# Im2col layout moved off TensorE: phase-split copies plus SBUF-to-SBUF DMAs replace the two transposes, with a re-indexed Toeplitz weight, reversed block order and a re-ordered setup phase

A Trainium2 kernel in raw Bass, reviewed for correctness before it was run.

## The reference

~~~python
import numpy as np
import jax
import jax.numpy as jnp
def _softmax(x, axis=-1):
    return jax.nn.softmax(x, axis=axis)
def _gelu(x):
    return jax.nn.gelu(x, approximate=True)
def _silu(x):
    return jax.nn.silu(x)
def _sigmoid(x):
    return jax.nn.sigmoid(x)
def _layernorm(x, axis=-1, eps=1e-05):
    m = jnp.mean(x, axis=axis, keepdims=True)
    v = jnp.var(x, axis=axis, keepdims=True)
    return (x - m) / jnp.sqrt(v + eps)
def _scatter_add(tgt, idx, src, axis=0):
    return tgt.at[idx].add(src)
def _segment_sum(src, seg, n):
    return jax.ops.segment_sum(src, seg, n)
kernel_name = 'mk_adaln_ffn_d1_seqx_r4_aed725'
def setup_inputs(seed: int=0):
    np.random.seed(seed)
    _w = jnp.asarray
    def _rec_inputs():
        import jax
        import jax.numpy as jnp
        _rk = jax.random.key(seed)
        x = -0.000125 + 0.9999 * jax.random.normal(jax.random.fold_in(_rk, 1), (32, 64, 1024), jnp.float32)
        _lenS = 64 - jax.random.randint(jax.random.fold_in(_rk, 7), (32,), 0, max(1, 64 // 4) + 1, jnp.int32)
        _lenS2 = 64 - jax.random.randint(jax.random.fold_in(_rk, 8), (32,), 0, max(1, 64 // 4) + 1, jnp.int32)
        cond_128 = 0.0061147 + 1.02565 * jax.random.normal(jax.random.fold_in(_rk, 11), (32, 128), jnp.float32)
        fside_S_0 = -0.022604 + 0.987366 * jax.random.normal(jax.random.fold_in(_rk, 12), (64,), jnp.float32)
        return (x, cond_128, fside_S_0)
    x, cond_128, fside_S_0 = _rec_inputs()
    def _L0_cond_setup():
        import jax, jax.numpy as jnp
        import numpy as np
        from jax import lax
        N, C_IN, L = (32, 64, 1024)
        C_OUT, K, GROUPS = (64, 9, 4)
        C_DIM, PAD, STRIDE = (128, 4, 1)
        key = jax.random.key(seed)
        k1, k2, k3, k4, k5 = jax.random.split(key, 5)
        x = jax.random.normal(k1, (N, C_IN, L), dtype=jnp.float32)
        c = jax.random.normal(k2, (N, C_DIM), dtype=jnp.float32)
        weight = jax.random.normal(k3, (C_OUT, C_IN // GROUPS, K), dtype=jnp.float32)
        c_weight = jax.random.normal(k4, (C_OUT, C_DIM), dtype=jnp.float32)
        bias = jax.random.normal(k5, (C_OUT,), dtype=jnp.float32)
        return {'x': x, 'c': c, 'weight': weight, 'c_weight': c_weight, 'bias': bias}
    _L0_cond_all = _L0_cond_setup()
    _L0_cond_in = {k: v for k, v in _L0_cond_all.items() if k in ('weight', 'c_weight')}
    del _L0_cond_all
    def _L0_ffn_setup():
        import jax, jax.numpy as jnp
        import numpy as np
        import math
        IN_DIM = 1024
        FEATURES = 1024
        BATCH, SEQ = (8, 512)
        key = jax.random.key(seed)
        kx, kk = jax.random.split(key)
        x = jax.random.normal(kx, (BATCH, SEQ, IN_DIM), dtype=jnp.float32)
        kernel = jax.random.randint(kk, (IN_DIM, FEATURES), 0, 2) > 0
        scale = jnp.asarray(1.0 / math.sqrt(IN_DIM), dtype=jnp.float32)
        return {'x': x, 'kernel': kernel, 'scale': scale}
    _L0_ffn_all = _L0_ffn_setup()
    _L0_ffn_in = {k: v for k, v in _L0_ffn_all.items() if k in ('kernel', 'scale')}
    del _L0_ffn_all
    return {'x': x, 'cond_128': cond_128, 'fside_S_0': fside_S_0, 'L0_cond_weight': _L0_cond_in['weight'], 'L0_cond_c_weight': _L0_cond_in['c_weight'], 'L0_ffn_kernel': _L0_ffn_in['kernel'], 'L0_ffn_scale': _L0_ffn_in['scale']}
def reference(x, cond_128, fside_S_0, L0_cond_weight, L0_cond_c_weight, L0_ffn_kernel, L0_ffn_scale):
    import jax
    import jax.numpy as jnp
    def _L0_cond_ref(x, c, weight, c_weight, bias):
        import jax, jax.numpy as jnp
        import numpy as np
        from jax import lax
        N, C_IN, L = (32, 64, 1024)
        C_OUT, K, GROUPS = (64, 9, 4)
        C_DIM, PAD, STRIDE = (128, 4, 1)
        out = lax.conv_general_dilated(x, weight, window_strides=(STRIDE,), padding=[(PAD, PAD)], dimension_numbers=('NCH', 'OIH', 'NCH'), feature_group_count=GROUPS)
        ctx = jnp.einsum('nd,od->no', c, c_weight)
        out = out + ctx[:, :, None] + bias[None, :, None]
        return out
    def _L0_ffn_ref(x, kernel, scale):
        import jax, jax.numpy as jnp
        import numpy as np
        import math
        IN_DIM = 1024
        FEATURES = 1024
        BATCH, SEQ = (8, 512)
        w = kernel.astype(x.dtype) * 2.0 - 1.0
        return scale * jnp.einsum('bsi,if->bsf', x, w)
    x = x + _L0_ffn_ref(_L0_cond_ref(x, cond_128, L0_cond_weight, L0_cond_c_weight, fside_S_0), L0_ffn_kernel, L0_ffn_scale)
    return x
_drawn_inputs = setup_inputs
def setup_inputs(seed=0):
    import zlib
    import numpy as np
    out = dict(_drawn_inputs(seed))
    spreads = {}
    factors = {}
    for name, (base, spread) in spreads.items():
        noise = np.random.default_rng([zlib.crc32(name.encode()), seed]).standard_normal(out[name].shape)
        drawn = base * np.exp(spread * noise) if base else spread * noise
        out[name] = jnp.asarray(drawn.astype(out[name].dtype))
    for name, factor in factors.items():
        out[name] = (out[name] * factor).astype(out[name].dtype)
    return out
~~~

## The kernel before

This version passed the check below.

~~~python
import concourse.bass as bass
from concourse import mybir
from contextlib import ExitStack
F32 = mybir.dt.float32
F32R = mybir.dt.float32r
ALU = mybir.AluOpType
ACT = mybir.ActivationFunctionType
P = 128
N, C, L = 32, 64, 1024
TAPS, PAD, GROUPS = 9, 4, 4
CG = C // GROUPS
B = P // CG
M = L // B
PAIRS = N * C // P
NG = 2 * GROUPS
HALF = NG // 2
D = 128
BANK = 512
FH = L // BANK
KP = TAPS + 2 * (B - 1)
def conv_product_kernel(nc, x, cond, bias, weight, c_weight, w_bool, scale, out):
    x_pairs = x.rearrange("(j a) c l -> j (a c) l", a=2)
    out_pairs = out.rearrange("(j a) c l -> j (a c) l", a=2)
    ctx = ExitStack()
    with ctx:
        def sb(name, shape, dt=F32):
            return ctx.enter_context(nc.sbuf_tensor(name, shape, dt))
        def ps(name, shape):
            return ctx.enter_context(nc.psum_tensor(name, shape, F32))
        def sem(name):
            return ctx.enter_context(nc.semaphore(name))
        ident = sb("ident", [P, P])
        ones = sb("ones", [P, P], F32R)
        w_bytes = sb("w_bytes", [P, B, L], mybir.dt.uint8)
        w_sign = sb("w_sign", [P, B, L], F32R)
        w_colsum = sb("w_colsum", [P, L])
        taps_nat = sb("taps_nat", [C, CG, TAPS])
        taps_pad = sb("taps_pad", [C, KP, CG])
        toeplitz = sb("toeplitz", [P, 2, GROUPS, B, CG])
        cond_nat = sb("cond_nat", [N, D])
        cw_nat = sb("cw_nat", [C, D])
        cond_t = sb("cond_t", [D, N])
        cw_t = sb("cw_t", [D, 2, C])
        bias_col = sb("bias_col", [P, 1])
        scale_col = sb("scale_col", [P, 1])
        shift = sb("shift", [P, PAIRS])
        tail_nat = sb("tail_nat", [P, CG, PAD])
        tail_blk = sb("tail_blk", [P, B, CG])
        tail_t = sb("tail_t", [P, N * GROUPS])
        x_nat = [sb(f"x_nat{s}", [P, PAD + L]) for s in range(2)]
        x_blk = [sb(f"x_blk{s}", [P, NG, B, CG]) for s in range(2)]
        x_tr = [sb(f"x_tr{s}", [P, NG, M + 1]) for s in range(2)]
        y_hi = [sb(f"y_hi{s}", [P, B, NG, CG], F32R) for s in range(2)]
        y_lo = [sb(f"y_lo{s}", [P, B, NG, CG], F32R) for s in range(2)]
        result = sb("result", [P, PAIRS, L])
        ps_t1 = ps("ps_t1", [P, B, P])
        ps_t2 = ps("ps_t2", [P, NG, M])
        ps_conv = ps("ps_conv", [P, NG, B, CG])
        ps_out = ps("ps_out", [P, FH, BANK])
        ps_toep = ps_conv[:, :, :, :].rearrange("r a b c -> r (a b c)").rearrange(
            "r (s p g o) -> r s p g o", s=2, p=B, g=GROUPS)
        ps_cond = ps_out[:, 0, 0:N]
        ps_cw = ps_out[:, 0, N:N + C]
        ps_tail = ps_out[:, 0, P:P + N * GROUPS]
        ps_ctx = ps_out[:, 1, 0:N]
        taps_in, w_in, small_in, col_in, tail_in = map(
            sem, ("taps_in", "w_in", "small_in", "col_in", "tail_in"))
        x_in = [sem(f"x_in{s}") for s in range(2)]
        ident_zero, ident_ok, taps_zero, taps_ok, ones_ok, pads_ok, tail_ok = map(
            sem, ("ident_zero", "ident_ok", "taps_zero", "taps_ok", "ones_ok", "pads_ok", "tail_ok"))
        toep_done, toep_ok, small_done, small_ok, ctx_done, shift_ok = map(
            sem, ("toep_done", "toep_ok", "small_done", "small_ok", "ctx_done", "shift_ok"))
        w_ok_act, w_ok_dve, colsum_done, colsum_ok = map(
            sem, ("w_ok_act", "w_ok_dve", "colsum_done", "colsum_ok"))
        t1_done, t2_done, conv_done, out_done = map(sem, ("t1_done", "t2_done", "conv_done", "out_done"))
        blk_ok, tr_ok, edge_ok, hi_ok, lo_ok = map(sem, ("blk_ok", "tr_ok", "edge_ok", "hi_ok", "lo_ok"))
        residual_ok, result_ok, stored = map(sem, ("residual_ok", "result_ok", "stored"))
        block = ctx.enter_context(nc.Block())
        FIRST, LAST = 1, PAIRS - 4
        def steps(eng, step):
            for i in range(-3, FIRST):
                step(i, i % 2)
            with eng.Fori(0, (LAST + 1 - FIRST) // 2) as t:
                for u in range(2):
                    step(2 * t + (FIRST + u), (FIRST + u) % 2)
            for i in range(LAST + 1, PAIRS):
                step(i, i % 2)
        def runs(j):
            return not isinstance(j, int) or 0 <= j < PAIRS
        def at(i, n):
            return isinstance(i, int) and i == n
        def reused(j):
            return not isinstance(j, int) or j >= 2
        def x_count(j, slot):
            return 16 * (j // 2 + 1) if isinstance(j, int) else 8 * (j - slot) + 16
        def row(ap, j):
            return ap[j] if isinstance(j, int) else ap[bass.ds(j, 1)].rearrange("a p l -> (a p) l")
        def line(tile, j, lo=0, hi=L):
            if isinstance(j, int):
                return tile[:, j, lo:hi]
            return tile[:, bass.ds(j, 1), lo:hi].rearrange("p a l -> p (a l)")
        @block.sync
        def _(sp):
            sp.dma_start(taps_nat[:, :, :], weight).then_inc(taps_in, 16)
            def load(j, slot):
                if reused(j):
                    sp.wait_ge(residual_ok, j - 1)
                sp.dma_start(x_nat[slot][:, PAD:PAD + L], row(x_pairs, j)).then_inc(x_in[slot], 16)
            def step(i, par):
                if runs(i + 3):
                    load(i + 3, 1 - par)
                if at(i, -3):
                    sp.dma_start(w_bytes[:, :, :], w_bool.rearrange("(m p) f -> m p f", p=B)).then_inc(w_in, 16)
                if at(i, PAIRS - 1):
                    for f in range(FH):
                        half = slice(f * BANK, (f + 1) * BANK)
                        sp.wait_ge(result_ok, FH * i + f + 1)
                        sp.dma_start(out_pairs[i][:, half], result[:, i, half]).then_inc(stored, 16)
                elif runs(i):
                    sp.wait_ge(result_ok, FH * i + FH)
                    sp.dma_start(row(out_pairs, i), line(result, i)).then_inc(stored, 16)
            steps(sp, step)
            sp.wait_ge(stored, 16 * (PAIRS + 1))
        @block.gpsimd
        def _(pool):
            nc.gpsimd.memset(ident[:, :], 0.0).then_inc(ident_zero, 1)
            pool.wait_ge(ident_zero, 1)
            nc.gpsimd.affine_select(out=ident[:, :], in_=ident[:, :], compare_op=ALU.not_equal, fill=1.0,
                                    base=0, pattern=[[-1, P]], channel_multiplier=1).then_inc(ident_ok, 1)
            nc.gpsimd.memset(ones[:, :].bitcast(F32), 1.0).then_inc(ones_ok, 1)
            pool.dma_start(tail_nat[:, :, :],
                           x.rearrange("n (g c) l -> (n g) c l", g=GROUPS)[:, :, L - PAD:L]).then_inc(tail_in, 16)
            nc.gpsimd.memset(tail_blk[:, PAD:B, :], 0.0).then_inc(tail_ok, 1)
            pool.wait_ge(tail_in, 16)
            nc.gpsimd.tensor_copy(tail_blk[:, 0:PAD, :].rearrange("r q c -> r c q"),
                                  tail_nat[:, :, :]).then_inc(tail_ok, 1)
        @block.scalar
        def _(act):
            act.dma_start(cond_nat[:, :], cond).then_inc(small_in, 16)
            act.dma_start(cw_nat[:, :], c_weight).then_inc(small_in, 16)
            act.dma_start(bias_col[0:C, :], bias).then_inc(col_in, 16)
            act.dma_start(bias_col[C:P, :], bias).then_inc(col_in, 16)
            act.dma_start(scale_col[:, :], scale.to_broadcast([P, 1])).then_inc(col_in, 16)
            for s in range(2):
                act.wait_ge(toep_done, s + 1)
                nc.scalar.copy(toeplitz[:, s].rearrange("r g p o -> r p g o"), ps_toep[:, s]).then_inc(toep_ok, 1)
            def blocks_out(j, slot):
                for h in range(2):
                    act.wait_ge(t1_done, 2 * j + h + 1)
                    if reused(j) and h == 0:
                        act.wait_ge(t2_done, 2 * j - 2)
                    q = slice(h * B // 2, (h + 1) * B // 2)
                    nc.scalar.copy(x_blk[slot][:, :, q, :].rearrange("m a q c -> m q a c"),
                                   ps_t1[:, q, :].rearrange("m q (a c) -> m q a c", c=CG)).then_inc(blk_ok, 1)
            def transposed_out(j, slot):
                for h in range(2):
                    act.wait_ge(t2_done, 2 * j + h + 1)
                    if reused(j) and h == 0:
                        act.wait_ge(conv_done, 2 * j - 2)
                    a = slice(h * HALF, (h + 1) * HALF)
                    nc.scalar.copy(x_tr[slot][:, a, 0:M], ps_t2[:, a, :]).then_inc(tr_ok, 1)
            def high_part(j, slot):
                for h in range(2):
                    act.wait_ge(conv_done, 2 * j + h + 1)
                    if reused(j) and h == 0:
                        act.wait_ge(out_done, FH * (j - 1))
                    a = slice(h * HALF, (h + 1) * HALF)
                    nc.scalar.copy(y_hi[slot][:, :, a, :].rearrange("m p a o -> m a p o"),
                                   ps_conv[:, a, :, :]).then_inc(hi_ok, 1)
            def step(i, par):
                if runs(i + 2):
                    blocks_out(i + 2, par)
                if runs(i + 1):
                    high_part(i + 1, 1 - par)
                if runs(i + 2):
                    transposed_out(i + 2, par)
                if at(i, -2):
                    act.wait_ge(w_in, 16)
                    nc.scalar.activation(w_sign[:, B // 2:B, :], w_bytes[:, B // 2:B, :], ACT.Copy,
                                         bias=-1.0, scale=2.0).then_inc(w_ok_act, 1)
            steps(act, step)
        @block.vector
        def _(dve):
            nc.vector.memset(taps_pad[:, :, :], 0.0).then_inc(taps_zero, 1)
            dve.wait_ge(taps_zero, 1)
            dve.wait_ge(taps_in, 16)
            nc.vector.tensor_copy(taps_pad[:, B - 1:B - 1 + TAPS, :].rearrange("o k c -> o c k"),
                                  taps_nat[:, :, :]).then_inc(taps_ok, 1)
            for s in range(2):
                nc.vector.memset(x_nat[s][:, 0:PAD], 0.0).then_inc(pads_ok, 1)
            dve.wait_ge(small_done, 1)
            nc.vector.tensor_copy(cond_t[:, :], ps_cond)
            for s in range(2):
                nc.vector.tensor_copy(cw_t[:, s, :], ps_cw)
            nc.vector.tensor_copy(tail_t[:, :], ps_tail).then_inc(small_ok, 1)
            dve.wait_ge(w_in, 16)
            for q in range(B // 2):
                last = nc.vector.tensor_scalar(w_sign[:, q, :], w_bytes[:, q, :], 2.0, -1.0, ALU.mult, ALU.add)
            last.then_inc(w_ok_dve, 1)
            dve.wait_ge(ctx_done, 1)
            dve.wait_ge(col_in, 48)
            for s in range(2):
                h = slice(s * C, (s + 1) * C)
                nc.vector.tensor_scalar(shift[h, :], ps_ctx[h].rearrange("r (j a) -> r a j", a=2)[:, s, :],
                                        bias_col[h, :], None, ALU.add).then_inc(shift_ok, 1)
            def edge(j, slot):
                if reused(j):
                    dve.wait_ge(conv_done, 2 * j - 2)
                a = slice(j * NG, (j + 1) * NG) if isinstance(j, int) else bass.ds(j * NG, NG)
                nc.vector.tensor_copy(x_tr[slot][:, :, M], tail_t[:, a]).then_inc(edge_ok, 1)
            def low_part(j, slot):
                for h in range(2):
                    dve.wait_ge(hi_ok, 2 * j + h + 1)
                    a = slice(h * HALF, (h + 1) * HALF)
                    nc.vector.tensor_tensor(y_lo[slot][:, :, a, :].rearrange("m p a o -> m a p o"),
                                            ps_conv[:, a, :, :],
                                            y_hi[slot][:, :, a, :].bitcast(F32).rearrange("m p a o -> m a p o"),
                                            ALU.subtract).then_inc(lo_ok, 1)
            def finish(i, f):
                dve.wait_ge(out_done, FH * i + f + 1)
                dve.wait_ge(residual_ok, i + 1)
                half = line(result, i, f * BANK, (f + 1) * BANK)
                nc.vector.scalar_tensor_tensor(half, ps_out[:, f, :], scale_col[:, :], half,
                                               ALU.mult, ALU.add).then_inc(result_ok, 1)
            def residual(j, slot):
                dve.wait_ge(t1_done, 2 * j + 2)
                nc.vector.scalar_tensor_tensor(line(result, j), w_colsum[:, :], shift_of(j),
                                               x_nat[slot][:, PAD:PAD + L],
                                               ALU.mult, ALU.add).then_inc(residual_ok, 1)
            def shift_of(j):
                return shift[:, j:j + 1] if isinstance(j, int) else shift[:, bass.ds(j, 1)]
            def colsum_out():
                for f in range(FH):
                    dve.wait_ge(colsum_done, f + 1)
                    last = nc.vector.tensor_scalar(w_colsum[:, f * BANK:(f + 1) * BANK], ps_out[:, f, :],
                                                   scale_col[:, :], None, ALU.mult)
                    last.then_inc(colsum_ok, 1)
                dve.wait_ge(colsum_ok, FH)
                dve.wait_ge(shift_ok, 2)
            def step(i, par):
                if at(i, -3):
                    colsum_out()
                if at(i, -3) or at(i, -2):
                    edge(i + 3, 1 - par)
                if runs(i):
                    finish(i, 0)
                if runs(i + 1):
                    low_part(i + 1, 1 - par)
                if runs(i):
                    finish(i, 1)
                if runs(i + 3):
                    residual(i + 3, 1 - par)
                    if not (at(i, -3) or at(i, -2)):
                        edge(i + 3, 1 - par)
            steps(dve, step)
        @block.tensor
        def _(pe):
            pe.wait_ge(ident_ok, 1)
            pe.wait_ge(taps_ok, 1)
            for s in range(2):
                for p in range(B):
                    k = (B - 1) - p + B * s
                    last = nc.tensor.transpose(ps_toep[:, s, p].rearrange("r g o -> r (g o)"),
                                               taps_pad[:, k:k + B, :].rearrange("o k c -> o (k c)"),
                                               ident[0:C, 0:C])
                last.then_inc(toep_done, 1)
            def transpose_1(j, slot):
                pe.wait_ge(x_in[slot], x_count(j, slot))
                blocks = x_nat[slot][:, 0:B * M].rearrange("r (m q) -> r q m", q=B)
                for h in range(2):
                    if not at(j, 0):
                        pe.wait_ge(blk_ok, 2 * j - 1 + h)
                    for q in range(h * B // 2, (h + 1) * B // 2):
                        last = nc.tensor.transpose(ps_t1[:, q, :], blocks[:, q, :], ident[:, :])
                    last.then_inc(t1_done, 1)
            def transpose_2(j, slot):
                for h in range(2):
                    if h == 0:
                        pe.wait_ge(blk_ok, 2 * j + 2)
                    if not at(j, 0):
                        pe.wait_ge(tr_ok, 2 * j - 1 + h)
                    for a in range(h * HALF, (h + 1) * HALF):
                        last = nc.tensor.transpose(ps_t2[:, a, :],
                                                   x_blk[slot][:, a].rearrange("m q c -> m (q c)"), ident[:, :])
                    last.then_inc(t2_done, 1)
            def conv(j, slot):
                for h in range(2):
                    pe.wait_ge(tr_ok, 2 * j + h + 1)
                    if h == 0:
                        pe.wait_ge(edge_ok, j + 1)
                    if not at(j, 0):
                        pe.wait_ge(lo_ok, 2 * j - 1 + h)
                    for g in range(GROUPS):
                        a = h * GROUPS + g
                        for s in range(2):
                            last = nc.tensor.matmul(ps_conv[:, a].rearrange("m p o -> m (p o)"),
                                                    x_tr[slot][:, a, s:s + M],
                                                    toeplitz[:, s, g].rearrange("r p o -> r (p o)"),
                                                    start=(s == 0), stop=(s == 1))
                    last.then_inc(conv_done, 1)
            def product(i, slot, f):
                if f == 0:
                    pe.wait_ge(lo_ok, 2 * i + 2)
                if not at(i, 0):
                    pe.wait_ge(result_ok, FH * i - FH + f + 1)
                for p in range(B):
                    for part in (y_hi, y_lo):
                        last = nc.tensor.matmul(ps_out[:, f, :], part[slot][:, p].rearrange("m a o -> m (a o)"),
                                                w_sign[:, p, f * BANK:(f + 1) * BANK],
                                                start=(p == 0 and part is y_hi), stop=(p == B - 1 and part is y_lo))
                last.then_inc(out_done, 1)
            def small_transposes():
                pe.wait_ge(small_in, 32)
                pe.wait_ge(tail_ok, 2)
                nc.tensor.transpose(ps_cond, cond_nat[:, :], ident[0:N, 0:N])
                nc.tensor.transpose(ps_cw, cw_nat[:, :], ident[0:C, 0:C])
                nc.tensor.transpose(ps_tail, tail_blk[:, :, :].rearrange("r q c -> r (q c)"),
                                    ident[:, :]).then_inc(small_done, 1)
            def context():
                pe.wait_ge(small_ok, 1)
                nc.tensor.matmul(ps_ctx, cw_t[:, :, :].rearrange("d s o -> d (s o)"), cond_t[:, :],
                                 start=True, stop=True).then_inc(ctx_done, 1)
            def column_sums():
                pe.wait_ge(ones_ok, 1)
                pe.wait_ge(w_ok_dve, 1)
                pe.wait_ge(w_ok_act, 1)
                pe.wait_ge(shift_ok, 2)
                for f in range(FH):
                    for p in range(B):
                        last = nc.tensor.matmul(ps_out[:, f, :], ones[:, :], w_sign[:, p, f * BANK:(f + 1) * BANK],
                                                start=(p == 0), stop=(p == B - 1))
                    last.then_inc(colsum_done, 1)
            def step(i, par):
                if at(i, -3):
                    pe.wait_ge(pads_ok, 2)
                if at(i, 0):
                    pe.wait_ge(colsum_ok, FH)
                if runs(i):
                    product(i, par, 0)
                if at(i, -1):
                    pe.wait_ge(toep_ok, 2)
                if runs(i + 1):
                    conv(i + 1, 1 - par)
                if runs(i + 2):
                    transpose_2(i + 2, par)
                if at(i, -2):
                    column_sums()
                if runs(i):
                    product(i, par, 1)
                if runs(i + 3):
                    transpose_1(i + 3, 1 - par)
                if at(i, -3):
                    small_transposes()
                    context()
            steps(pe, step)
    return nc
def kernel(x, cond_128, fside_S_0, L0_cond_weight, L0_cond_c_weight, L0_ffn_kernel, L0_ffn_scale):
    import numpy as np
    import concourse.bacc as bacc
    from concourse.bass_utils import run_bass_kernel_spmd
    nc = bacc.Bacc("TRN2", target_bir_lowering=False, num_devices=1)
    arrays = {
        "x": np.ascontiguousarray(x),
        "cond": np.ascontiguousarray(cond_128),
        "bias": np.ascontiguousarray(fside_S_0).reshape(C, 1),
        "weight": np.ascontiguousarray(L0_cond_weight),
        "c_weight": np.ascontiguousarray(L0_cond_c_weight),
        "w_bool": np.ascontiguousarray(L0_ffn_kernel),
        "scale": np.ascontiguousarray(L0_ffn_scale).reshape(1, 1),
    }
    args = [nc.dram_tensor(name, a.shape, mybir.dt.from_np(a.dtype), kind="ExternalInput").ap()
            for name, a in arrays.items()]
    out = nc.dram_tensor("out", (N, C, L), F32, kind="ExternalOutput").ap()
    conv_product_kernel(nc, *args, out)
    r = run_bass_kernel_spmd(nc, [arrays], core_ids=[0])
    return r.results[0]["out"]
~~~

## The change

The earlier version reached the (channel, position) layout for the grouped convolution with two TensorE transposes and two ScalarE evacuations per pair. This version pads each row at both ends, lets ScalarE split it into eight phases in `x_phase`, and lets eight SBUF-to-SBUF DMAs per pair spread 16 channels by 8 phases over the 128 partitions of `x_blk`. The Toeplitz operand is rebuilt to match from an expanded tap table, with rows ordered (c, q) and block position reversed, so the product reads `w_sign[:, B - 1 - u]`. TensorE is left with the convolution and the product, and the freed PSUM gives the setup transposes tensors of their own.

~~~diff
--- before.py
+++ after.py
@@ -10,14 +10,16 @@
 TAPS, PAD, GROUPS = 9, 4, 4
 CG = C // GROUPS
 B = P // CG
 M = L // B
+PITCH = 192
 PAIRS = N * C // P
 NG = 2 * GROUPS
 HALF = NG // 2
 D = 128
 BANK = 512
 FH = L // BANK
+T = 2 * B
 KP = TAPS + 2 * (B - 1)
 def conv_product_kernel(nc, x, cond, bias, weight, c_weight, w_bool, scale, out):
     x_pairs = x.rearrange("(j a) c l -> j (a c) l", a=2)
     out_pairs = out.rearrange("(j a) c l -> j (a c) l", a=2)
@@ -28,54 +30,47 @@
         def ps(name, shape):
             return ctx.enter_context(nc.psum_tensor(name, shape, F32))
         def sem(name):
             return ctx.enter_context(nc.semaphore(name))
-        ident = sb("ident", [P, P])
+        x_phase = [sb(f"x_phase{s}", [P, B, PITCH]) for s in range(2)]
+        x_blk = [sb(f"x_blk{s}", [P, NG, PITCH]) for s in range(2)]
+        x_nat = [sb(f"x_nat{s}", [P, PAD + L + PAD]) for s in range(2)]
+        y_hi = [sb(f"y_hi{s}", [P, B, NG, CG], F32R) for s in range(2)]
+        y_lo = [sb(f"y_lo{s}", [P, B, NG, CG], F32R) for s in range(2)]
+        result = sb("result", [P, PAIRS, L])
+        ident = sb("ident", [C, C])
         ones = sb("ones", [P, P], F32R)
         w_bytes = sb("w_bytes", [P, B, L], mybir.dt.uint8)
         w_sign = sb("w_sign", [P, B, L], F32R)
         w_colsum = sb("w_colsum", [P, L])
         taps_nat = sb("taps_nat", [C, CG, TAPS])
-        taps_pad = sb("taps_pad", [C, KP, CG])
+        taps_pad = sb("taps_pad", [C, CG, KP])
+        taps_exp = sb("taps_exp", [C, T, CG, B])
         toeplitz = sb("toeplitz", [P, 2, GROUPS, B, CG])
         cond_nat = sb("cond_nat", [N, D])
         cw_nat = sb("cw_nat", [C, D])
         cond_t = sb("cond_t", [D, N])
         cw_t = sb("cw_t", [D, 2, C])
         bias_col = sb("bias_col", [P, 1])
         scale_col = sb("scale_col", [P, 1])
         shift = sb("shift", [P, PAIRS])
-        tail_nat = sb("tail_nat", [P, CG, PAD])
-        tail_blk = sb("tail_blk", [P, B, CG])
-        tail_t = sb("tail_t", [P, N * GROUPS])
-        x_nat = [sb(f"x_nat{s}", [P, PAD + L]) for s in range(2)]
-        x_blk = [sb(f"x_blk{s}", [P, NG, B, CG]) for s in range(2)]
-        x_tr = [sb(f"x_tr{s}", [P, NG, M + 1]) for s in range(2)]
-        y_hi = [sb(f"y_hi{s}", [P, B, NG, CG], F32R) for s in range(2)]
-        y_lo = [sb(f"y_lo{s}", [P, B, NG, CG], F32R) for s in range(2)]
-        result = sb("result", [P, PAIRS, L])
-        ps_t1 = ps("ps_t1", [P, B, P])
-        ps_t2 = ps("ps_t2", [P, NG, M])
         ps_conv = ps("ps_conv", [P, NG, B, CG])
         ps_out = ps("ps_out", [P, FH, BANK])
-        ps_toep = ps_conv[:, :, :, :].rearrange("r a b c -> r (a b c)").rearrange(
-            "r (s p g o) -> r s p g o", s=2, p=B, g=GROUPS)
-        ps_cond = ps_out[:, 0, 0:N]
-        ps_cw = ps_out[:, 0, N:N + C]
-        ps_tail = ps_out[:, 0, P:P + N * GROUPS]
-        ps_ctx = ps_out[:, 1, 0:N]
-        taps_in, w_in, small_in, col_in, tail_in = map(
-            sem, ("taps_in", "w_in", "small_in", "col_in", "tail_in"))
+        ps_toep = ps("ps_toep", [P, 2, B, C])
+        ps_cond = ps("ps_cond", [D, N])
+        ps_cw = ps("ps_cw", [D, C])
+        taps_in, w_in, small_in, col_in = map(sem, ("taps_in", "w_in", "small_in", "col_in"))
         x_in = [sem(f"x_in{s}") for s in range(2)]
-        ident_zero, ident_ok, taps_zero, taps_ok, ones_ok, pads_ok, tail_ok = map(
-            sem, ("ident_zero", "ident_ok", "taps_zero", "taps_ok", "ones_ok", "pads_ok", "tail_ok"))
-        toep_done, toep_ok, small_done, small_ok, ctx_done, shift_ok = map(
-            sem, ("toep_done", "toep_ok", "small_done", "small_ok", "ctx_done", "shift_ok"))
+        blk_in = [[sem(f"blk_in{s}_{h}") for h in range(2)] for s in range(2)]
+        ident_zero, ident_ok, taps_zero, taps_ok, ones_ok, pads_ok = map(
+            sem, ("ident_zero", "ident_ok", "taps_zero", "taps_ok", "ones_ok", "pads_ok"))
+        exp_ok_act, exp_ok_dve, toep_done, toep_ok, small_done, small_ok, ctx_done, shift_ok = map(
+            sem, ("exp_ok_act", "exp_ok_dve", "toep_done", "toep_ok", "small_done", "small_ok",
+                  "ctx_done", "shift_ok"))
         w_ok_act, w_ok_dve, colsum_done, colsum_ok = map(
             sem, ("w_ok_act", "w_ok_dve", "colsum_done", "colsum_ok"))
-        t1_done, t2_done, conv_done, out_done = map(sem, ("t1_done", "t2_done", "conv_done", "out_done"))
-        blk_ok, tr_ok, edge_ok, hi_ok, lo_ok = map(sem, ("blk_ok", "tr_ok", "edge_ok", "hi_ok", "lo_ok"))
-        residual_ok, result_ok, stored = map(sem, ("residual_ok", "result_ok", "stored"))
+        conv_done, out_done, phase_ok, hi_ok, lo_ok, residual_ok, result_ok, stored = map(
+            sem, ("conv_done", "out_done", "phase_ok", "hi_ok", "lo_ok", "residual_ok", "result_ok", "stored"))
         block = ctx.enter_context(nc.Block())
         FIRST, LAST = 1, PAIRS - 4
         def steps(eng, step):
             for i in range(-3, FIRST):
@@ -92,26 +87,39 @@
         def reused(j):
             return not isinstance(j, int) or j >= 2
         def x_count(j, slot):
             return 16 * (j // 2 + 1) if isinstance(j, int) else 8 * (j - slot) + 16
+        def blk_count(j, slot):
+            return GROUPS * x_count(j, slot)
         def row(ap, j):
             return ap[j] if isinstance(j, int) else ap[bass.ds(j, 1)].rearrange("a p l -> (a p) l")
         def line(tile, j, lo=0, hi=L):
             if isinstance(j, int):
                 return tile[:, j, lo:hi]
             return tile[:, bass.ds(j, 1), lo:hi].rearrange("p a l -> p (a l)")
         @block.sync
         def _(sp):
-            sp.dma_start(taps_nat[:, :, :], weight).then_inc(taps_in, 16)
             def load(j, slot):
                 if reused(j):
                     sp.wait_ge(residual_ok, j - 1)
                 sp.dma_start(x_nat[slot][:, PAD:PAD + L], row(x_pairs, j)).then_inc(x_in[slot], 16)
+            def to_blocks(j, slot):
+                if reused(j):
+                    sp.wait_ge(conv_done, 2 * j - 2)
+                sp.wait_ge(phase_ok, j + 1)
+                for a in range(NG):
+                    sp.dma_start(x_blk[slot][:, a, 0:M + 1],
+                                 x_phase[slot][a * CG:(a + 1) * CG, :, 0:M + 1]
+                                 ).then_inc(blk_in[slot][a // GROUPS], 16)
             def step(i, par):
+                if at(i, -3):
+                    sp.dma_start(taps_nat[:, :, :], weight).then_inc(taps_in, 16)
                 if runs(i + 3):
                     load(i + 3, 1 - par)
                 if at(i, -3):
                     sp.dma_start(w_bytes[:, :, :], w_bool.rearrange("(m p) f -> m p f", p=B)).then_inc(w_in, 16)
+                if runs(i + 2):
+                    to_blocks(i + 2, par)
                 if at(i, PAIRS - 1):
                     for f in range(FH):
                         half = slice(f * BANK, (f + 1) * BANK)
                         sp.wait_ge(result_ok, FH * i + f + 1)
@@ -125,56 +133,54 @@
         def _(pool):
             nc.gpsimd.memset(ident[:, :], 0.0).then_inc(ident_zero, 1)
             pool.wait_ge(ident_zero, 1)
             nc.gpsimd.affine_select(out=ident[:, :], in_=ident[:, :], compare_op=ALU.not_equal, fill=1.0,
-                                    base=0, pattern=[[-1, P]], channel_multiplier=1).then_inc(ident_ok, 1)
+                                    base=0, pattern=[[-1, C]], channel_multiplier=1).then_inc(ident_ok, 1)
+            for s in range(2):
+                nc.gpsimd.memset(x_nat[s][:, 0:PAD], 0.0).then_inc(pads_ok, 1)
+                nc.gpsimd.memset(x_nat[s][:, PAD + L:PAD + L + PAD], 0.0).then_inc(pads_ok, 1)
             nc.gpsimd.memset(ones[:, :].bitcast(F32), 1.0).then_inc(ones_ok, 1)
-            pool.dma_start(tail_nat[:, :, :],
-                           x.rearrange("n (g c) l -> (n g) c l", g=GROUPS)[:, :, L - PAD:L]).then_inc(tail_in, 16)
-            nc.gpsimd.memset(tail_blk[:, PAD:B, :], 0.0).then_inc(tail_ok, 1)
-            pool.wait_ge(tail_in, 16)
-            nc.gpsimd.tensor_copy(tail_blk[:, 0:PAD, :].rearrange("r q c -> r c q"),
-                                  tail_nat[:, :, :]).then_inc(tail_ok, 1)
+        def expand_taps(copy, qs):
+            for q in qs:
+                last = copy(taps_exp[:, :, :, q], taps_pad[:, :, q:q + T].rearrange("o c t -> o t c"))
+            return last
         @block.scalar
         def _(act):
             act.dma_start(cond_nat[:, :], cond).then_inc(small_in, 16)
             act.dma_start(cw_nat[:, :], c_weight).then_inc(small_in, 16)
             act.dma_start(bias_col[0:C, :], bias).then_inc(col_in, 16)
             act.dma_start(bias_col[C:P, :], bias).then_inc(col_in, 16)
             act.dma_start(scale_col[:, :], scale.to_broadcast([P, 1])).then_inc(col_in, 16)
-            for s in range(2):
-                act.wait_ge(toep_done, s + 1)
-                nc.scalar.copy(toeplitz[:, s].rearrange("r g p o -> r p g o"), ps_toep[:, s]).then_inc(toep_ok, 1)
-            def blocks_out(j, slot):
-                for h in range(2):
-                    act.wait_ge(t1_done, 2 * j + h + 1)
-                    if reused(j) and h == 0:
-                        act.wait_ge(t2_done, 2 * j - 2)
-                    q = slice(h * B // 2, (h + 1) * B // 2)
-                    nc.scalar.copy(x_blk[slot][:, :, q, :].rearrange("m a q c -> m q a c"),
-                                   ps_t1[:, q, :].rearrange("m q (a c) -> m q a c", c=CG)).then_inc(blk_ok, 1)
-            def transposed_out(j, slot):
-                for h in range(2):
-                    act.wait_ge(t2_done, 2 * j + h + 1)
-                    if reused(j) and h == 0:
-                        act.wait_ge(conv_done, 2 * j - 2)
-                    a = slice(h * HALF, (h + 1) * HALF)
-                    nc.scalar.copy(x_tr[slot][:, a, 0:M], ps_t2[:, a, :]).then_inc(tr_ok, 1)
+            act.wait_ge(taps_ok, 1)
+            expand_taps(nc.scalar.copy, range(B // 2)).then_inc(exp_ok_act, 1)
+            def to_phases(j, slot):
+                act.wait_ge(x_in[slot], x_count(j, slot))
+                if at(j, 0):
+                    act.wait_ge(pads_ok, 4)
+                if reused(j):
+                    for h in range(2):
+                        act.wait_ge(blk_in[slot][h], blk_count(j - 2, slot))
+                nc.scalar.copy(x_phase[slot][:, :, 0:M + 1],
+                               x_nat[slot][:, :].rearrange("r (m q) -> r q m", q=B)).then_inc(phase_ok, 1)
             def high_part(j, slot):
                 for h in range(2):
                     act.wait_ge(conv_done, 2 * j + h + 1)
                     if reused(j) and h == 0:
                         act.wait_ge(out_done, FH * (j - 1))
                     a = slice(h * HALF, (h + 1) * HALF)
-                    nc.scalar.copy(y_hi[slot][:, :, a, :].rearrange("m p a o -> m a p o"),
+                    nc.scalar.copy(y_hi[slot][:, :, a, :].rearrange("m u a o -> m a u o"),
                                    ps_conv[:, a, :, :]).then_inc(hi_ok, 1)
             def step(i, par):
-                if runs(i + 2):
-                    blocks_out(i + 2, par)
                 if runs(i + 1):
                     high_part(i + 1, 1 - par)
-                if runs(i + 2):
-                    transposed_out(i + 2, par)
+                if runs(i + 3):
+                    to_phases(i + 3, 1 - par)
+                if at(i, -3):
+                    for s in range(2):
+                        act.wait_ge(toep_done, s + 1)
+                        nc.scalar.copy(toeplitz[:, s].rearrange("r g u o -> r u g o"),
+                                       ps_toep[:, s].rearrange("r u (g o) -> r u g o", g=GROUPS)
+                                       ).then_inc(toep_ok, 1)
                 if at(i, -2):
                     act.wait_ge(w_in, 16)
                     nc.scalar.activation(w_sign[:, B // 2:B, :], w_bytes[:, B // 2:B, :], ACT.Copy,
                                          bias=-1.0, scale=2.0).then_inc(w_ok_act, 1)
@@ -183,176 +189,121 @@
         def _(dve):
             nc.vector.memset(taps_pad[:, :, :], 0.0).then_inc(taps_zero, 1)
             dve.wait_ge(taps_zero, 1)
             dve.wait_ge(taps_in, 16)
-            nc.vector.tensor_copy(taps_pad[:, B - 1:B - 1 + TAPS, :].rearrange("o k c -> o c k"),
-                                  taps_nat[:, :, :]).then_inc(taps_ok, 1)
+            nc.vector.tensor_copy(taps_pad[:, :, B - 1:B - 1 + TAPS], taps_nat[:, :, :]).then_inc(taps_ok, 1)
+            dve.wait_ge(taps_ok, 1)
+            expand_taps(nc.vector.tensor_copy, range(B // 2, B)).then_inc(exp_ok_dve, 1)
+            dve.wait_ge(small_done, 1)
+            nc.vector.tensor_copy(cond_t[:, :], ps_cond[:, :])
             for s in range(2):
-                nc.vector.memset(x_nat[s][:, 0:PAD], 0.0).then_inc(pads_ok, 1)
-            dve.wait_ge(small_done, 1)
-            nc.vector.tensor_copy(cond_t[:, :], ps_cond)
-            for s in range(2):
-                nc.vector.tensor_copy(cw_t[:, s, :], ps_cw)
-            nc.vector.tensor_copy(tail_t[:, :], ps_tail).then_inc(small_ok, 1)
+                last = nc.vector.tensor_copy(cw_t[:, s, :], ps_cw[:, :])
+            last.then_inc(small_ok, 1)
             dve.wait_ge(w_in, 16)
-            for q in range(B // 2):
-                last = nc.vector.tensor_scalar(w_sign[:, q, :], w_bytes[:, q, :], 2.0, -1.0, ALU.mult, ALU.add)
+            for p in range(B // 2):
+                last = nc.vector.tensor_scalar(w_sign[:, p, :], w_bytes[:, p, :], 2.0, -1.0, ALU.mult, ALU.add)
             last.then_inc(w_ok_dve, 1)
             dve.wait_ge(ctx_done, 1)
             dve.wait_ge(col_in, 48)
             for s in range(2):
                 h = slice(s * C, (s + 1) * C)
-                nc.vector.tensor_scalar(shift[h, :], ps_ctx[h].rearrange("r (j a) -> r a j", a=2)[:, s, :],
+                nc.vector.tensor_scalar(shift[h, :], ps_cond[h, :].rearrange("r (j a) -> r a j", a=2)[:, s, :],
                                         bias_col[h, :], None, ALU.add).then_inc(shift_ok, 1)
-            def edge(j, slot):
-                if reused(j):
-                    dve.wait_ge(conv_done, 2 * j - 2)
-                a = slice(j * NG, (j + 1) * NG) if isinstance(j, int) else bass.ds(j * NG, NG)
-                nc.vector.tensor_copy(x_tr[slot][:, :, M], tail_t[:, a]).then_inc(edge_ok, 1)
+            for f in range(FH):
+                dve.wait_ge(colsum_done, f + 1)
+                nc.vector.tensor_scalar(w_colsum[:, f * BANK:(f + 1) * BANK], ps_out[:, f, :],
+                                        scale_col[:, :], None, ALU.mult).then_inc(colsum_ok, 1)
+            dve.wait_ge(colsum_ok, FH)
+            dve.wait_ge(shift_ok, 2)
             def low_part(j, slot):
                 for h in range(2):
                     dve.wait_ge(hi_ok, 2 * j + h + 1)
                     a = slice(h * HALF, (h + 1) * HALF)
-                    nc.vector.tensor_tensor(y_lo[slot][:, :, a, :].rearrange("m p a o -> m a p o"),
+                    nc.vector.tensor_tensor(y_lo[slot][:, :, a, :].rearrange("m u a o -> m a u o"),
                                             ps_conv[:, a, :, :],
-                                            y_hi[slot][:, :, a, :].bitcast(F32).rearrange("m p a o -> m a p o"),
+                                            y_hi[slot][:, :, a, :].bitcast(F32).rearrange("m u a o -> m a u o"),
                                             ALU.subtract).then_inc(lo_ok, 1)
             def finish(i, f):
                 dve.wait_ge(out_done, FH * i + f + 1)
                 dve.wait_ge(residual_ok, i + 1)
                 half = line(result, i, f * BANK, (f + 1) * BANK)
                 nc.vector.scalar_tensor_tensor(half, ps_out[:, f, :], scale_col[:, :], half,
                                                ALU.mult, ALU.add).then_inc(result_ok, 1)
             def residual(j, slot):
-                dve.wait_ge(t1_done, 2 * j + 2)
-                nc.vector.scalar_tensor_tensor(line(result, j), w_colsum[:, :], shift_of(j),
+                dve.wait_ge(phase_ok, j + 1)
+                shift_j = shift[:, j:j + 1] if isinstance(j, int) else shift[:, bass.ds(j, 1)]
+                nc.vector.scalar_tensor_tensor(line(result, j), w_colsum[:, :], shift_j,
                                                x_nat[slot][:, PAD:PAD + L],
                                                ALU.mult, ALU.add).then_inc(residual_ok, 1)
-            def shift_of(j):
-                return shift[:, j:j + 1] if isinstance(j, int) else shift[:, bass.ds(j, 1)]
-            def colsum_out():
-                for f in range(FH):
-                    dve.wait_ge(colsum_done, f + 1)
-                    last = nc.vector.tensor_scalar(w_colsum[:, f * BANK:(f + 1) * BANK], ps_out[:, f, :],
-                                                   scale_col[:, :], None, ALU.mult)
-                    last.then_inc(colsum_ok, 1)
-                dve.wait_ge(colsum_ok, FH)
-                dve.wait_ge(shift_ok, 2)
             def step(i, par):
-                if at(i, -3):
-                    colsum_out()
-                if at(i, -3) or at(i, -2):
-                    edge(i + 3, 1 - par)
                 if runs(i):
                     finish(i, 0)
                 if runs(i + 1):
                     low_part(i + 1, 1 - par)
                 if runs(i):
                     finish(i, 1)
                 if runs(i + 3):
                     residual(i + 3, 1 - par)
-                    if not (at(i, -3) or at(i, -2)):
-                        edge(i + 3, 1 - par)
             steps(dve, step)
         @block.tensor
         def _(pe):
             pe.wait_ge(ident_ok, 1)
-            pe.wait_ge(taps_ok, 1)
+            pe.wait_ge(small_in, 32)
+            nc.tensor.transpose(ps_cond[:, :], cond_nat[:, :], ident[0:N, 0:N])
+            nc.tensor.transpose(ps_cw[:, :], cw_nat[:, :], ident[:, :]).then_inc(small_done, 1)
+            pe.wait_ge(exp_ok_act, 1)
+            pe.wait_ge(exp_ok_dve, 1)
             for s in range(2):
+                for u in range(B):
+                    last = nc.tensor.transpose(ps_toep[:, s, u], taps_exp[:, B * s + u].rearrange("o c q -> o (c q)"),
+                                               ident[:, :])
+                last.then_inc(toep_done, 1)
+            pe.wait_ge(small_ok, 1)
+            nc.tensor.matmul(ps_cond[:, :], cw_t[:, :, :].rearrange("d s o -> d (s o)"), cond_t[:, :],
+                             start=True, stop=True).then_inc(ctx_done, 1)
+            pe.wait_ge(ones_ok, 1)
+            pe.wait_ge(w_ok_dve, 1)
+            pe.wait_ge(w_ok_act, 1)
+            for f in range(FH):
                 for p in range(B):
-                    k = (B - 1) - p + B * s
-                    last = nc.tensor.transpose(ps_toep[:, s, p].rearrange("r g o -> r (g o)"),
-                                               taps_pad[:, k:k + B, :].rearrange("o k c -> o (k c)"),
-                                               ident[0:C, 0:C])
-                last.then_inc(toep_done, 1)
-            def transpose_1(j, slot):
-                pe.wait_ge(x_in[slot], x_count(j, slot))
-                blocks = x_nat[slot][:, 0:B * M].rearrange("r (m q) -> r q m", q=B)
-                for h in range(2):
-                    if not at(j, 0):
-                        pe.wait_ge(blk_ok, 2 * j - 1 + h)
-                    for q in range(h * B // 2, (h + 1) * B // 2):
-                        last = nc.tensor.transpose(ps_t1[:, q, :], blocks[:, q, :], ident[:, :])
-                    last.then_inc(t1_done, 1)
-            def transpose_2(j, slot):
-                for h in range(2):
-                    if h == 0:
-                        pe.wait_ge(blk_ok, 2 * j + 2)
-                    if not at(j, 0):
-                        pe.wait_ge(tr_ok, 2 * j - 1 + h)
-                    for a in range(h * HALF, (h + 1) * HALF):
-                        last = nc.tensor.transpose(ps_t2[:, a, :],
-                                                   x_blk[slot][:, a].rearrange("m q c -> m (q c)"), ident[:, :])
-                    last.then_inc(t2_done, 1)
+                    last = nc.tensor.matmul(ps_out[:, f, :], ones[:, :], w_sign[:, p, f * BANK:(f + 1) * BANK],
+                                            start=(p == 0), stop=(p == B - 1))
+                last.then_inc(colsum_done, 1)
             def conv(j, slot):
                 for h in range(2):
-                    pe.wait_ge(tr_ok, 2 * j + h + 1)
-                    if h == 0:
-                        pe.wait_ge(edge_ok, j + 1)
+                    pe.wait_ge(blk_in[slot][h], blk_count(j, slot))
                     if not at(j, 0):
                         pe.wait_ge(lo_ok, 2 * j - 1 + h)
                     for g in range(GROUPS):
                         a = h * GROUPS + g
                         for s in range(2):
-                            last = nc.tensor.matmul(ps_conv[:, a].rearrange("m p o -> m (p o)"),
-                                                    x_tr[slot][:, a, s:s + M],
-                                                    toeplitz[:, s, g].rearrange("r p o -> r (p o)"),
+                            last = nc.tensor.matmul(ps_conv[:, a].rearrange("m u o -> m (u o)"),
+                                                    x_blk[slot][:, a, s:s + M],
+                                                    toeplitz[:, s, g].rearrange("r u o -> r (u o)"),
                                                     start=(s == 0), stop=(s == 1))
                     last.then_inc(conv_done, 1)
             def product(i, slot, f):
                 if f == 0:
                     pe.wait_ge(lo_ok, 2 * i + 2)
                 if not at(i, 0):
                     pe.wait_ge(result_ok, FH * i - FH + f + 1)
-                for p in range(B):
+                for u in range(B):
                     for part in (y_hi, y_lo):
-                        last = nc.tensor.matmul(ps_out[:, f, :], part[slot][:, p].rearrange("m a o -> m (a o)"),
-                                                w_sign[:, p, f * BANK:(f + 1) * BANK],
-                                                start=(p == 0 and part is y_hi), stop=(p == B - 1 and part is y_lo))
+                        last = nc.tensor.matmul(ps_out[:, f, :], part[slot][:, u].rearrange("m a o -> m (a o)"),
+                                                w_sign[:, B - 1 - u, f * BANK:(f + 1) * BANK],
+                                                start=(u == 0 and part is y_hi), stop=(u == B - 1 and part is y_lo))
                 last.then_inc(out_done, 1)
-            def small_transposes():
-                pe.wait_ge(small_in, 32)
-                pe.wait_ge(tail_ok, 2)
-                nc.tensor.transpose(ps_cond, cond_nat[:, :], ident[0:N, 0:N])
-                nc.tensor.transpose(ps_cw, cw_nat[:, :], ident[0:C, 0:C])
-                nc.tensor.transpose(ps_tail, tail_blk[:, :, :].rearrange("r q c -> r (q c)"),
-                                    ident[:, :]).then_inc(small_done, 1)
-            def context():
-                pe.wait_ge(small_ok, 1)
-                nc.tensor.matmul(ps_ctx, cw_t[:, :, :].rearrange("d s o -> d (s o)"), cond_t[:, :],
-                                 start=True, stop=True).then_inc(ctx_done, 1)
-            def column_sums():
-                pe.wait_ge(ones_ok, 1)
-                pe.wait_ge(w_ok_dve, 1)
-                pe.wait_ge(w_ok_act, 1)
-                pe.wait_ge(shift_ok, 2)
-                for f in range(FH):
-                    for p in range(B):
-                        last = nc.tensor.matmul(ps_out[:, f, :], ones[:, :], w_sign[:, p, f * BANK:(f + 1) * BANK],
-                                                start=(p == 0), stop=(p == B - 1))
-                    last.then_inc(colsum_done, 1)
             def step(i, par):
-                if at(i, -3):
-                    pe.wait_ge(pads_ok, 2)
                 if at(i, 0):
                     pe.wait_ge(colsum_ok, FH)
                 if runs(i):
                     product(i, par, 0)
                 if at(i, -1):
                     pe.wait_ge(toep_ok, 2)
                 if runs(i + 1):
                     conv(i + 1, 1 - par)
-                if runs(i + 2):
-                    transpose_2(i + 2, par)
-                if at(i, -2):
-                    column_sums()
                 if runs(i):
                     product(i, par, 1)
-                if runs(i + 3):
-                    transpose_1(i + 3, 1 - par)
-                if at(i, -3):
-                    small_transposes()
-                    context()
             steps(pe, step)
     return nc
 def kernel(x, cond_128, fside_S_0, L0_cond_weight, L0_cond_c_weight, L0_ffn_kernel, L0_ffn_scale):
     import numpy as np
~~~

## The check

The check is the build for the chip, then a run in the instruction-level simulator with its race detector on. The run must end, and the outputs must be finite and agree with the reference within bounds. The ways it can end:

A. it passes
B. a data race: two accesses to the same memory (SBUF, PSUM or DRAM) that nothing orders, a PSUM bank conflict among them
C. a semaphore race: a wait that different increments can meet, or an increment or clear that is not ordered with a wait and can change what the wait sees
D. deadlock or hang: instructions wait on each other for ever, whether the build finds the cycle, the simulator stops, or the run times out
E. NaN or inf turns up in an output or on the way
F. wrong values: finite, but they differ from the reference by more than the check allows
G. a read of memory that was never written or still holds another tile's data, or an access out of bounds
H. the build refuses the kernel: no space, an operand or instruction that the hardware rules do not allow, or a check of the builder such as low-precision accumulation
I. the chip stops the program with an error

## The review, before the run

**Layout.** `x_phase[r, q, m]` holds padded element 8m+q. The row length is 4+1024+4 = 1032 = 129·8, so the `r (m q)` split is exact.

DMA `a` reads 16 partitions × 8 × 129 and writes 128 × 129, so the destination partition is 8c+q. `taps_exp[o, t, c, q] = taps_pad[o, c, q+t]`, and its transpose also has rows (c, q). The largest index is 7+15 = 22 = KP-1.

With t = 8s+u the tap is 8s+q+u-7 and the input position is 8m+8s+q, so the output position is 8m+7-u. `w_sign[:, B - 1 - u, ...]` picks exactly that row. The group order in `toeplitz` (`r g u o`) and the hi/lo split agree.

**x_nat.** `load(j)` waits `residual_ok >= j-1`, which is residual(j-2). That residual waited `phase_ok >= j-1`, so ScalarE's read is also finished. The four pad memsets give `pads_ok` 4, and ScalarE waits for 4 before its first read. Later loads never touch the pads.

**x_phase.** `to_phases(j)` waits on both `blk_in[slot][h]` at `blk_count(j - 2, slot)`, so all eight DMAs that read the old contents have completed. Columns 129 to 191 are neither written nor read.

**x_blk.** `to_blocks(j)` waits `conv_done >= 2j-2`, both halves of conv(j-2), and `phase_ok >= j+1`. conv waits on each half's semaphore before reading it.

**blk_in counts.** Four DMAs × 16 = 64 per pair and half. `GROUPS * x_count` gives 64·(j//2+1), and the symbolic form 4·(8(j-slot)+16) agrees. The next batch on a semaphore needs conv(j) and to_phases(j+2), and both have already waited for the full current count. No later increment can stand in for a missing one. The Trainium skill's DMA page warns about two DMAs sharing a semaphore; here only the full total is awaited.

**y_hi, y_lo, ps_conv, ps_out, result.** In steady state the waits that guard their reuse are unchanged. `out_done >= 2(j-1)` covers product(j-2), and `lo_ok >= 2j-1+h` covers the previous low_part.

**PSUM.** `ps_conv`, `ps_out` and `ps_toep` are 4 KiB each, two banks apiece, and `ps_cond` and `ps_cw` are small, so everything fits in 16 KiB. `ps_toep[:, s]` is exactly one bank, so ScalarE drains one while TensorE fills the other. The context matmul overwrites `ps_cond` after `small_ok`, which follows its read. Dropping the `shift_ok` wait before the column sums is sound because the context no longer lives in `ps_out`.

**taps_exp.** ScalarE and VectorE write interleaved but disjoint `q` without ordering between them. TensorE waits for both. The earlier version already passed with interleaved unordered writes (`x_tr[..., M]` beside `0:M`), so this is not a new hazard.

**Deadlock.** At i=-1, SP's load(2) needs residual(0), which follows VectorE's column sums. Those need TensorE, which needs `w_ok_act`. ScalarE reaches that after to_phases(0), the Toeplitz copies and to_phases(1), all fed by loads without waits.

In steady state at step i, SP needs residual(i+1), conv(i), to_phases(i+2) and finish(i). All but finish(i) come from step i-1 of the other engines, and finish(i) needs nothing from a later SP step. `stored` ends at 15+2 = 17 increments of 16, as awaited.

**SBUF.** About 172 KiB per partition, under the roughly 208 KiB usable per the Trainium skill's SBUF page.

**Least trusted.** `sp.dma_start(x_blk[slot][:, a, 0:M + 1], x_phase[slot][a * CG:(a + 1) * CG, :, 0:M + 1])` has a 2-D destination and a 3-D source of equal size. Every other DMA here has matching shapes. On each side only dim 0 steps partitions, which respects the partition rule of the Trainium skill's DMA page. Outer sizes 128 and 16 share 16 engines, and both sides move 516-byte runs. The remaining risk is a builder that insists on equal shapes, or one that rewrites the destination with partitions in a later dim. Nothing shown says it does either.

Chances: A 0.70, B 0.04, C 0.03, D 0.03, E 0.01, F 0.05, G 0.02, H 0.11, I 0.01.

Forecast: A

## The result

The version passed the check.

## Why

The version passed, so the build accepted the new DMAs, the race detector found no unordered pair, and the values agreed with the reference. The reasons below come from counting in the code. No run above leaves one of these waits out, so every failure given for a slip is not run.

**The mismatched DMA.** `sp.dma_start(x_blk[slot][:, a, 0:M + 1],` takes a 128 × 129 destination from a 16 × 8 × 129 source. In row order, source (c, q) must become partition 8c+q, the row order that `taps_exp[:, B * s + u].rearrange("o c q -> o (c q)")` gives the Toeplitz operand. The pass confirms that pairing in the simulator. A (q, c) order on one side only would have paired channels with the wrong taps and given finite wrong values.

**Reuse of x_phase.** Eight DMAs read a slot. `act.wait_ge(blk_in[slot][h], blk_count(j - 2, slot))` runs for both halves before ScalarE writes the slot again. The order does not hang on these waits alone: `high_part(j - 2)` comes earlier in the same ScalarE step and waits for both halves of conv(j-2), each of which waited for its half of `blk_in`.

**Reuse of x_nat.** It has two readers, ScalarE in `to_phases` and VectorE in `residual`, but the load waits on one semaphore, `sp.wait_ge(residual_ok, j - 1)`. That covers both because `residual` begins with `dve.wait_ge(phase_ok, j + 1)`, which follows ScalarE's copy. Had `residual` waited on `x_in` instead, `residual_ok` would no longer have covered ScalarE's read, but `to_blocks(j - 2)`, which SP runs one step before this load, waits `phase_ok >= j - 1` and would still have held the load behind it.

**Reuse of x_blk.** `sp.wait_ge(conv_done, 2 * j - 2)` covers both halves of conv(j-2). With 2j-3 this wait alone would cover only the first half, although the wait `phase_ok >= j+1` also follows `high_part(j - 2)`, which waits for both.

**Counts on blk_in.** Four DMAs add 64 per pair and half. For j = 3, slot 1, the integer form gives 4·16·2 = 128 and the symbolic form gives 4·(8·2+16) = 128. The next batch on that semaphore waits for conv(j) and `to_phases(j+2)`, and both have already waited for the full count. Later increments therefore cannot fill an earlier total.

**Tap arithmetic.** Row (c, q) at column m+s is padded position 8m+8s+q. Its tap is 8s+q+u-7, so the output position is 8m+7-u. `w_sign[:, B - 1 - u, f * BANK:(f + 1) * BANK]` selects that row. The old index without the reversal would have given finite wrong products.

**Pads.** Column 128 holds padded positions 1024 to 1031, and its last four come from the new tail memset. `act.wait_ge(pads_ok, 4)` counts all four memsets. Columns 129 to 191 of `x_phase` and `x_blk` are never written, and every access stops at `M + 1`.

**Setup.** Dropping `pe.wait_ge(shift_ok, 2)` before the column sums is safe because the context product now lands in `ps_cond` and no longer in `ps_out`. Dropping it while keeping the old aliasing would have let TensorE write where VectorE still read. In `ps_toep`, each `s` is one 2 KiB bank, so ScalarE drains one while TensorE fills the other.

**Not settled.** Nothing shown gives the form in which the builder emits the mismatched DMA, any timing, the purpose of `PITCH = 192`, or the margin by which the values agree.

## On a chip

By the DMA page, an `x_blk` destination in which a later dim steps partitions would put the data elsewhere on a chip. This rests on the partition rule from the DMA page that the review cites; the code as written keeps partitions in dim 0 on both sides, and the emitted form is not shown.

## The review in hindsight

The forecast was right. What decided it was following reuse through more than one engine. The sentence "That residual waited `phase_ok >= j-1`, so ScalarE's read is also finished" closes the `x_nat` hazard by one route; SP's own earlier wait on `phase_ok` in `to_blocks(j - 2)`, which the review does not mention, closes it by another. The `blk_in` argument did the same for shared counts by showing that both waiters pass before the next batch may start.

The review also put its doubt in the right place. It named the 2-D to 3-D DMA, checked sizes and partition steps, and gave the builder's refusal 0.11. The pass answers that for the build and the simulator.

There is one small slip. In the deadlock paragraph, "All but finish(i) come from step i-1 of the other engines" is not exact, because residual(i+1) runs in VectorE's step i-2. The dependency is older than stated, so the conclusion stands.

## What to carry to other kernels

When a transform moves from compute engines to DMAs, list every reader of each reused buffer and check that the waits the writer has passed, taken together, follow all of them, directly or through another engine's wait. Where several DMAs share a semaphore, wait only for the full total, and show that the next batch cannot start before that total has landed. When a layout or block order changes, derive the output index again from both operands and check it against the slice used downstream.
